# A change to a kernel

A Trainium2 kernel in Tile for eight cores. Each change is traced through the code before it is run; then its result is given, and at the end why.

## The inputs

From the reference program:

~~~python
kernel_name = 'mk_decoder_postln_d1_seqx_r4_ecc4c3'
~~~

The reference program's inputs, by name, type and shape, before any split over the cores:

~~~text
x: bfloat16 [32, 256, 256]
ctx_1024: bfloat16 [32, 120, 256]
fside_1xSxS2_0: bfloat16 [1, 256, 120]
L0_attn_Wq: bfloat16 [256, 256]
L0_attn_Wk: bfloat16 [16, 256]
L0_attn_Wv: bfloat16 [16, 256]
L0_xattn_W1: bfloat16 [256, 256]
L0_xattn_b1: bfloat16 [256]
L0_xattn_W2: bfloat16 [256, 256]
L0_xattn_b2: bfloat16 [256]
L0_ffn_Wg: bfloat16 [8, 256]
L0_ffn_W1: bfloat16 [8, 1024, 256]
L0_ffn_b1: bfloat16 [8, 1024]
L0_ffn_Wo: bfloat16 [256, 512]
L0_ffn_bo: bfloat16 [256]
~~~

## The kernel

This version passes the check below.

~~~python
import heapq
import concourse.bass as bass
import concourse.tile as tile
from concourse import mybir
BF = mybir.dt.bfloat16
F32 = mybir.dt.float32
ALU = mybir.AluOpType
ACTF = mybir.ActivationFunctionType
AX = mybir.AxisListType
ALL = [list(range(8))]
GROUPS = [[0, 1], [2, 3]]
TGS = [2 * len(bs) for bs in GROUPS]
NVS = [2 * t + 7 for t in TGS]
GOF = {b: (g, 2 * i) for g, bs in enumerate(GROUPS) for i, b in enumerate(bs)}
MESH = ("core_a", "core_b", "hbm")
def input_shard_spec():
    return {
        "x": (MESH, None, None),
        "ctx_1024": (MESH, None, None),
        "L0_ffn_W1": (MESH, None, None),
        "L0_ffn_b1": (MESH, None),
    }
def kernel(tc, ins, outs):
    nc = tc.nc
    x, ctxd, fside = ins["x"], ins["ctx_1024"], ins["fside_1xSxS2_0"]
    out = outs[0]
    from contextlib import ExitStack
    with ExitStack() as es:
        cp = es.enter_context(tc.sbuf_pool(name="cp", bufs=1))
        wp = es.enter_context(tc.sbuf_pool(name="wp", bufs=2))
        sp = es.enter_context(tc.sbuf_pool(name="sp", bufs=4))
        ps = es.enter_context(tc.psum_pool(name="ps", bufs=4))
        po = es.enter_context(tc.psum_pool(name="po", bufs=1))
        pm = es.enter_context(tc.psum_pool(name="pm", bufs=1))
        MT = ["m0"]
        x_n = [cp.tile([128, 2, 256], BF, name=f"x_n{b}") for b in range(4)]
        for b in range(4):
            nc.sync.dma_start(out=x_n[b][:], in_=x[b].rearrange("(p t) d -> p t d", t=2))
        wq_n = cp.tile([128, 2, 256], BF, name="wq_n")
        nc.scalar.dma_start(out=wq_n[:], in_=ins["L0_attn_Wq"].rearrange("(t p) d -> p t d", p=128))
        wkv_n = cp.tile([32, 256], BF, name="wkv_n")
        nc.scalar.dma_start(out=wkv_n[0:16, :], in_=ins["L0_attn_Wk"][:, :])
        nc.scalar.dma_start(out=wkv_n[16:32, :], in_=ins["L0_attn_Wv"][:, :])
        w1x = cp.tile([128, 2, 256], BF, name="w1x")
        nc.sync.dma_start(out=w1x[:], in_=ins["L0_xattn_W1"].rearrange("(t p) d -> p t d", p=128))
        w2x = cp.tile([128, 2, 256], BF, name="w2x")
        nc.sync.dma_start(out=w2x[:], in_=ins["L0_xattn_W2"].rearrange("(t p) d -> p t d", p=128))
        ctx_n = cp.tile([120, 4, 256], BF, name="ctx_n")
        nc.sync.dma_start(out=ctx_n[:], in_=ctxd.rearrange("b j d -> j b d"))
        fs = cp.tile([128, 2, 120], BF, name="fs")
        nc.sync.dma_start(out=fs[:], in_=fside[0].rearrange("(p t) j -> p t j", t=2))
        w1f = cp.tile([128, 8, 256], BF, name="w1f")
        nc.sync.dma_start(out=w1f[:], in_=ins["L0_ffn_W1"][0].rearrange("(k p) d -> p k d", p=128))
        wo_n = cp.tile([128, 2, 512], BF, name="wo_n")
        nc.sync.dma_start(out=wo_n[:], in_=ins["L0_ffn_Wo"].rearrange("(t p) d -> p t d", p=128))
        wg_n = cp.tile([8, 256], BF, name="wg_n")
        nc.sync.dma_start(out=wg_n[:], in_=ins["L0_ffn_Wg"][:, :])
        b1x = cp.tile([128, 2], BF, name="b1x")
        b2x = cp.tile([128, 2], BF, name="b2x")
        with nc.allow_non_contiguous_dma(reason="bias columns"):
            nc.sync.dma_start(out=b1x[:], in_=ins["L0_xattn_b1"].rearrange("(t p) -> p t", p=128))
            nc.sync.dma_start(out=b2x[:], in_=ins["L0_xattn_b2"].rearrange("(t p) -> p t", p=128))
        bo_b = cp.tile([128, 256], BF, name="bo_b")
        nc.sync.dma_start(out=bo_b[:], in_=ins["L0_ffn_bo"][:].partition_broadcast(128))
        ident = cp.tile([128, 128], BF, name="ident")
        nc.gpsimd.memset(ident[:], 0.0)
        nc.gpsimd.affine_select(out=ident[:], in_=ident[:], pattern=[[-1, 128]], compare_op=ALU.not_equal,
                                fill=1.0, base=0, channel_multiplier=1)
        negh = cp.tile([128, 8], F32, name="negh")
        nc.gpsimd.memset(negh[:], -0.5)
        mask = cp.tile([128, 8], F32, name="mask")
        nc.gpsimd.memset(mask[:], 1.0)
        nc.gpsimd.affine_select(out=mask[:], in_=mask[:], pattern=[[-16, 8]], compare_op=ALU.is_ge,
                                fill=0.0, base=0, channel_multiplier=1)
        nc.gpsimd.affine_select(out=mask[:], in_=mask[:], pattern=[[16, 8]], compare_op=ALU.is_ge,
                                fill=0.0, base=15, channel_multiplier=-1)
        upper = cp.tile([128, 128], BF, name="upper")
        nc.gpsimd.memset(upper[:], 1.0)
        nc.gpsimd.affine_select(out=upper[:], in_=upper[:], pattern=[[1, 128]], compare_op=ALU.is_gt,
                                fill=0.0, base=0, channel_multiplier=-1)
        ones = cp.tile([128, 128], BF, name="ones")
        nc.gpsimd.memset(ones[:], 1.0)
        one8 = cp.tile([128, 8], F32, name="one8")
        nc.gpsimd.memset(one8[:], 1.0)
        iota8 = cp.tile([128, 8], F32, name="iota8")
        nc.gpsimd.iota(iota8[:], pattern=[[1, 8]], base=0, channel_multiplier=0,
                       allow_small_or_imprecise_dtypes=True)
        iota512 = cp.tile([128, 8], F32, name="iota512")
        nc.gpsimd.iota(iota512[:], pattern=[[512, 8]], base=0, channel_multiplier=0,
                       allow_small_or_imprecise_dtypes=True)
        iotat = cp.tile([1, max(NVS)], F32, name="iotat")
        nc.gpsimd.iota(iotat[:], pattern=[[128, max(NVS)]], base=0, channel_multiplier=0,
                       allow_small_or_imprecise_dtypes=True)
        Xs = [nc.dram_tensor(f"Xs{g}", [8 * 512 + 128, 258], BF).ap() for g in range(2)]
        Ys = nc.dram_tensor("Ys", [NVS[0] * 128, 512], BF).ap()
        Cs = [nc.dram_tensor(f"Cs{g}", [TGS[g] * 256, 512], BF).ap() for g in range(2)]
        xg = [cp.tile([128, NVS[g], 258], BF, name=f"xg{g}") for g in range(2)]
        I32 = mybir.dt.int32
        nc.vector.memset(xg[0][:], 0.0)
        nc.gpsimd.memset(xg[0][:].bitcast(I32)[:, :, 128:129], 1 << 20)
        xs = [[cp.tile([128, 2, 258], BF, name=f"xs{b}_{k}") for k in range(2)] for b in range(4)]
        for b in range(4):
            for k in range(2):
                nc.gpsimd.memset(xs[b][k][:, :, 255:256], 1.0)
                nc.gpsimd.iota(xs[b][k][:].bitcast(I32)[:, :, 128:129], pattern=[[256, 2]],
                               base=256 * GOF[b][1] + k, channel_multiplier=2)
        def T(dst, src):
            nc.tensor.transpose(dst, src, ident[0:src.shape[0], 0:src.shape[0]])
        xT = [cp.tile([128, 2, 256], BF, name=f"xT{b}") for b in range(4)]
        def xpose(b):
            p = pm.tile([128, 2, 256], BF, name="p_t", tag=MT[0])
            for kt in range(2):
                for t in range(2):
                    T(p[:, kt, t * 128:(t + 1) * 128], x_n[b][:, t, kt * 128:(kt + 1) * 128])
            nc.vector.tensor_copy(xT[b][:], p[:])
        xpose(0)
        MT[0] = "m1"
        wqT = cp.tile([128, 2, 256], BF, name="wqT")
        p = pm.tile([128, 2, 256], BF, name="p_t", tag=MT[0])
        for kt in range(2):
            for mt in range(2):
                T(p[:, kt, mt * 128:(mt + 1) * 128], wq_n[:, mt, kt * 128:(kt + 1) * 128])
        nc.vector.tensor_copy(wqT[:], p[:])
        MT[0] = "m0"
        wvT = cp.tile([128, 2, 16], BF, name="wvT")
        wkr = cp.tile([128, 2, 8, 16], BF, name="wkr")
        p = pm.tile([128, 2, 32], BF, name="p_t", tag=MT[0])
        for kt in range(2):
            T(p[:, kt, :], wkv_n[:, kt * 128:(kt + 1) * 128])
        for kt in range(2):
            nc.vector.tensor_copy(wkr[:, kt], p[:, kt, 0:16].unsqueeze(1).to_broadcast([128, 8, 16]))
        nc.vector.tensor_copy(wvT[:], p[:, :, 16:32])
        qT = [cp.tile([128, 2, 256], BF, name=f"qT{b}") for b in range(4)]
        kT = [wp.tile([128, 8, 256], BF, name="kT", bufs=4) for b in range(4)]
        va = [cp.tile([128, 2, 17], BF, name=f"va{b}") for b in range(4)]
        def qkv(b):
            if b > 0:
                xpose(b)
            yield
            p = pm.tile([128, 2, 256], F32, name="p_t", tag=MT[0])
            for mt in range(2):
                for kt in range(2):
                    nc.tensor.matmul(p[:, mt, :], wqT[:, kt, mt * 128:(mt + 1) * 128], xT[b][:, kt, :],
                                     start=kt == 0, stop=kt == 1)
            nc.scalar.copy(qT[b][:], p[:])
            yield
            p = pm.tile([128, 256], F32, name="p_t", tag=MT[0])
            for kt in range(2):
                nc.tensor.matmul(p[:], wkr[:, kt].rearrange("p a b -> p (a b)"), xT[b][:, kt, :],
                                 start=kt == 0, stop=kt == 1)
            kr = wp.tile([128, 256], BF, name="kr")
            nc.vector.tensor_copy(kr[:], p[:])
            if b == 0:
                for j in range(8):
                    nc.vector.tensor_scalar(kT[b][:, j, :], kr[:], mask[:, j:j + 1], None, ALU.mult)
            else:
                nc.gpsimd.tensor_tensor(kT[b][:], kr[:].unsqueeze(1).to_broadcast([128, 8, 256]),
                                        mask[:].unsqueeze(2).to_broadcast([128, 8, 256]), ALU.mult)
            nc.gpsimd.memset(va[b][:, :, 16:17], 1.0)
            yield
            p = pm.tile([128, 2, 16], F32, name="p_t", tag=MT[0])
            for t in range(2):
                for kt in range(2):
                    nc.tensor.matmul(p[:, t, :], xT[b][:, kt, t * 128:(t + 1) * 128], wvT[:, kt, :],
                                     start=kt == 0, stop=kt == 1)
            nc.vector.tensor_copy(va[b][:, :, 0:16], p[:])
        def ln(z, outp, last=None):
            st = sp.tile([128, 2, 6], F32, name="st")
            mv = sp.tile([128, 2, 2], F32, name="mv")
            for t in range(2):
                nc.vector.bn_stats(st[:, t, :], z[:, t, :])
                nc.vector.bn_aggr(mv[:, t, :], st[:, t, :])
            rs = sp.tile([128, 2], F32, name="rs")
            ve = sp.tile([128, 2], F32, name="ve")
            nc.vector.tensor_scalar(ve[:], mv[:, :, 1], 1e-5, None, ALU.add)
            nc.gpsimd.tensor_tensor(rs[:], ve[:], negh[:, 0:2], ALU.pow)
            n = 256 if last is None else 255
            for t in range(2):
                nc.vector.tensor_scalar(outp[:, t, 0:n], z[:, t, 0:n], mv[:, t, 0:1], rs[:, t:t + 1],
                                        ALU.subtract, ALU.mult)
            if last is not None:
                for t in range(2):
                    nc.gpsimd.tensor_scalar(last[:, t:t + 1], z[:, t, 255:256], mv[:, t, 0:1], rs[:, t:t + 1],
                                            ALU.subtract, ALU.mult)
        x1 = [cp.tile([128, 2, 256], BF, name=f"x1_{b}") for b in range(4)]
        def attention(b):
            o = [po.tile([128, 16, 17], F32, name=f"o{t}", tag=f"o{t}") for t in range(2)]
            def pv(j, Ps):
                for mt in range(2):
                    for t in range(2):
                        for kt in range(2):
                            nc.tensor.matmul(o[t][:, mt * 8 + j, :], Ps[kt][:, mt, t * 128:(t + 1) * 128],
                                             va[b][:, kt, :], start=kt == 0, stop=kt == 1)
            prev = None
            for j in range(8):
                Ps = []
                for kt in range(2):
                    s = ps.tile([128, 2, 256], F32, name="s", tag="s")
                    nc.tensor.matmul(s[:], kT[b][:, j, kt * 128:(kt + 1) * 128], qT[b][:], start=True, stop=True)
                    P = wp.tile([128, 2, 256], BF, name="P", bufs=6)
                    nc.scalar.activation(P[:], s[:], ACTF.Exp, scale=0.25)
                    Ps.append(P)
                    if kt == 1 and prev is not None:
                        pv(j - 1, prev)
                    yield
                prev = Ps
            pv(7, prev)
            yield
            z = wp.tile([128, 2, 256], F32, name="z1", tag="z", bufs=4)
            for t in range(2):
                r = sp.tile([128, 16], F32, name="r16")
                nc.vector.reciprocal(r[:], o[t][:, :, 16])
                nc.vector.tensor_tensor(z[:, t, :].rearrange("p (h d) -> p h d", d=16), o[t][:, :, 0:16],
                                        r[:].unsqueeze(2).to_broadcast([128, 16, 16]), ALU.mult)
                nc.gpsimd.tensor_tensor(z[:, t, :], z[:, t, :], x_n[b][:, t, :], ALU.add)
            yield
            ln(z, x1[b])
        G = cp.tile([128, 2, 480], BF, name="G")
        mb = cp.tile([128, 4, 2, 120], F32, name="mb")
        def xprep():
            w2T = cp.tile([128, 2, 256], BF, name="w2T")
            p = pm.tile([128, 2, 256], BF, name="p_t", tag=MT[0])
            for kt in range(2):
                for mt in range(2):
                    T(p[:, kt, mt * 128:(mt + 1) * 128], w2x[:, mt, kt * 128:(kt + 1) * 128])
            nc.vector.tensor_copy(w2T[:], p[:])
            yield
            wcT = cp.tile([128, 2, 256], BF, name="wcT")
            p = pm.tile([128, 2, 256], F32, name="p_t", tag=MT[0])
            for it in range(2):
                for m in range(2):
                    nc.tensor.matmul(p[:, it, :], w1x[:, m, it * 128:(it + 1) * 128], w2T[:, m, :],
                                     start=m == 0, stop=m == 1)
            nc.vector.tensor_copy(wcT[:], p[:])
            yield
            wc = cp.tile([128, 2, 256], BF, name="wc")
            p = pm.tile([128, 2, 256], F32, name="p_t", tag=MT[0])
            for ot in range(2):
                for m in range(2):
                    nc.tensor.matmul(p[:, ot, :], w2T[:, m, ot * 128:(ot + 1) * 128], w1x[:, m, :],
                                     start=m == 0, stop=m == 1)
            nc.vector.tensor_copy(wc[:], p[:])
            yield
            bc = cp.tile([128, 2], F32, name="bc")
            p = pm.tile([128, 2], F32, name="p_t", tag=MT[0])
            for ot in range(2):
                for m in range(2):
                    nc.tensor.matmul(p[:, ot:ot + 1], w2T[:, m, ot * 128:(ot + 1) * 128], b1x[:, m:m + 1],
                                     start=m == 0, stop=m == 1)
            nc.vector.tensor_tensor(bc[:], p[:], b2x[:], ALU.add)
            bcr = cp.tile([128, 2, 128], BF, name="bcr")
            nc.vector.tensor_copy(bcr[:], bc[:].unsqueeze(2).to_broadcast([128, 2, 128]))
            yield
            ctxT = cp.tile([128, 2, 480], BF, name="ctxT")
            for kt in range(2):
                p = pm.tile([128, 480], BF, name="p_t", tag=MT[0])
                for b in range(4):
                    T(p[:, b * 120:(b + 1) * 120], ctx_n[:, b, kt * 128:(kt + 1) * 128])
                nc.vector.tensor_copy(ctxT[:, kt, :], p[:])
            yield
            kpT = cp.tile([128, 2, 480], BF, name="kpT")
            for ot in range(2):
                p = pm.tile([128, 480], F32, name="p_t", tag=MT[0])
                for kt in range(2):
                    nc.tensor.matmul(p[:], wcT[:, kt, ot * 128:(ot + 1) * 128], ctxT[:, kt, :],
                                     start=kt == 0, stop=kt == 1)
                nc.vector.tensor_scalar(kpT[:, ot, :], p[:], bc[:, ot:ot + 1], None, ALU.add)
            yield
            for it in range(2):
                p = pm.tile([128, 480], F32, name="p_t", tag=MT[0])
                for ot in range(2):
                    nc.tensor.matmul(p[:], wc[:, ot, it * 128:(it + 1) * 128], kpT[:, ot, :],
                                     start=ot == 0, stop=ot == 1)
                nc.vector.tensor_scalar(G[:, it, :], p[:], 1.0 / 16, None, ALU.mult)
            yield
            p = pm.tile([128, 4, 120], F32, name="p_t", tag=MT[0])
            for ot in range(2):
                nc.tensor.matmul(p[:].rearrange("p b j -> p (b j)"), bcr[:, ot, :], kpT[:, ot, :],
                                 start=ot == 0, stop=ot == 1)
            for t in range(2):
                nc.vector.scalar_tensor_tensor(mb[:, :, t, :], p[:], 1.0 / 16,
                                               fs[:, t, :].unsqueeze(1).to_broadcast([128, 4, 120]),
                                               ALU.mult, ALU.add)
        wall = cp.tile([128, 8, 2048], BF, name="wall")
        wgT = cp.tile([128, 2, 8], BF, name="wgT")
        woT = cp.tile([128, 4, 256], BF, name="woT")
        def fprep():
            w1c = cp.tile([128, 8, 256], BF, name="w1c")
            nc.gpsimd.tensor_tensor(w1c[:], w1f[:], w1f[:, :, 255:256].to_broadcast([128, 8, 256]), ALU.subtract)
            mine = cp.tile([128, 2, 1024], BF, name="mine")
            for kt in range(2):
                p = pm.tile([128, 8, 128], BF, name="p_t", tag=MT[0])
                for k in range(8):
                    T(p[:, k, :], w1c[:, k, kt * 128:(kt + 1) * 128])
                nc.vector.tensor_copy(mine[:, kt, :], p[:].rearrange("p a b -> p (a b)"))
                yield
            nc.sync.dma_start(out=mine[127:128, 1, :], in_=ins["L0_ffn_b1"][:, :])
            with tc.collective(replica_groups=ALL, shared_outs=[wall[:]], sems=1) as cc:
                (recv,) = cc.sems
                inc = cc.remote_dma_broadcast_einops(wall[:], mine[:].rearrange("p a b -> p (a b)"),
                                                     remote_sem=recv, repeat="R p f -> S p R f")
                cc.wait_inc(recv, inc, acquire=[wall[:]])
        def gprep():
            wgc = cp.tile([8, 256], BF, name="wgc")
            nc.gpsimd.tensor_tensor(wgc[:], wg_n[:], wg_n[:, 255:256].to_broadcast([8, 256]), ALU.subtract)
            p = pm.tile([128, 2, 8], BF, name="p_t", tag=MT[0])
            for kt in range(2):
                T(p[:, kt, :], wgc[:, kt * 128:(kt + 1) * 128])
            nc.vector.tensor_copy(wgT[:], p[:])
            yield
            p = pm.tile([128, 4, 256], BF, name="p_t", tag=MT[0])
            for k in range(4):
                for t in range(2):
                    T(p[:, k, t * 128:(t + 1) * 128], wo_n[:, t, k * 128:(k + 1) * 128])
            nc.vector.tensor_copy(woT[:], p[:])
        def transpose_tokens(dst, src):
            p = pm.tile([128, 2, 256], BF, name="p_t", tag=MT[0])
            for kt in range(2):
                for t in range(2):
                    T(p[:, kt, t * 128:(t + 1) * 128], src[:, t, kt * 128:(kt + 1) * 128])
            nc.vector.tensor_copy(dst[:], p[:])
        l255 = [cp.tile([128, 2], F32, name=f"l255_{b}") for b in range(4)]
        def xattn(b):
            x1T = wp.tile([128, 2, 256], BF, name="x1T")
            transpose_tokens(x1T, x1[b])
            p = pm.tile([128, 2, 120], F32, name="p_t", tag=MT[0])
            for t in range(2):
                for kt in range(2):
                    nc.tensor.matmul(p[:, t, :], x1T[:, kt, t * 128:(t + 1) * 128],
                                     G[:, kt, b * 120:(b + 1) * 120], start=kt == 0, stop=kt == 1)
            yield
            s2 = wp.tile([128, 2, 120], F32, name="s2")
            nm = sp.tile([128, 2], F32, name="nm")
            P2 = wp.tile([128, 2, 120], BF, name="P2")
            sm = sp.tile([128, 2], F32, name="sm")
            for t in range(2):
                nc.vector.tensor_tensor_reduce(s2[:, t, :], p[:, t, :], mb[:, b, t, :], -1.0, 3e38,
                                               ALU.add, ALU.min, nm[:, t:t + 1])
                nc.scalar.activation(P2[:, t, :], s2[:, t, :], ACTF.Exp, scale=-1.0, bias=nm[:, t:t + 1],
                                     accum_out=sm[:, t:t + 1])
            yield
            rm = sp.tile([128, 2], F32, name="rm")
            nc.vector.reciprocal(rm[:], sm[:])
            pt = pm.tile([120, 2, 128], BF, name="p_t", tag=MT[0])
            for t in range(2):
                T(pt[:, t, :], P2[:, t, :])
            P2T = wp.tile([120, 2, 128], BF, name="P2T")
            nc.vector.tensor_copy(P2T[:], pt[:])
            yield
            p = pm.tile([128, 2, 256], F32, name="p_t", tag=MT[0])
            for t in range(2):
                nc.tensor.matmul(p[:, t, :], P2T[:, t, :], ctx_n[:, b, :], start=True, stop=True)
            yield
            z = wp.tile([128, 2, 256], F32, name="z2", tag="z", bufs=4)
            for t in range(2):
                nc.vector.scalar_tensor_tensor(z[:, t, :], p[:, t, :], rm[:, t:t + 1], x1[b][:, t, :],
                                               ALU.mult, ALU.add)
            xsT = wp.tile([128, 2, 256], BF, name="xsT")
            ln(z, xs[b][0], last=l255[b])
            nc.vector.tensor_copy(xs[b][1][:, :, 0:255], xs[b][0][:, :, 0:255])
            yield
            transpose_tokens(xsT, xs[b][0])
            yield
            gate(b, xsT)
            rank(b)
            yield
            dispatch(b)
        x2b = [cp.tile([128, 2, 256], F32, name=f"x2b{b}") for b in range(4)]
        m8 = [cp.tile([128, TGS[g], 8], F32, name=f"m8_{g}") for g in range(2)]
        mi = [cp.tile([128, TGS[g], 8], mybir.dt.uint32, name=f"mi{g}") for g in range(2)]
        wts = [cp.tile([128, TGS[g], 2], F32, name=f"wts{g}") for g in range(2)]
        posi = [cp.tile([128, 2, TGS[g]], mybir.dt.uint32, name=f"posi{g}") for g in range(2)]
        erow = [cp.tile([1, NVS[g]], I32, name=f"erow{g}") for g in range(2)]
        ohall = [cp.tile([128, TGS[g], 8], BF, name=f"ohall{g}") for g in range(2)]
        emap = [cp.tile([1, NVS[g]], mybir.dt.int32, name=f"emap{g}") for g in range(2)]
        def gate(b, xsT):
            g, t0 = GOF[b]
            p = pm.tile([128, 2, 8], F32, name="p_t", tag=MT[0])
            for t in range(2):
                for kt in range(2):
                    nc.tensor.matmul(p[:, t, :], xsT[:, kt, t * 128:(t + 1) * 128], wgT[:, kt, :],
                                     start=kt == 0, stop=kt == 1)
            for t in range(2):
                nc.vector.max(m8[g][:, t0 + t, :], p[:, t, :])
                nc.vector.max_index(mi[g][:, t0 + t, :], m8[g][:, t0 + t, :], p[:, t, :])
        def rank(b):
            g, t0 = GOF[b]
            oh = wp.tile([128, 2, 2, 8], BF, name="oh")
            nc.vector.tensor_tensor(oh[:], iota8[:].unsqueeze(1).unsqueeze(1).to_broadcast([128, 2, 2, 8]),
                                    mi[g][:, t0:t0 + 2, 0:2].rearrange("p t k -> p k t").unsqueeze(3)
                                    .to_broadcast([128, 2, 2, 8]), ALU.is_equal)
            nc.vector.tensor_tensor(ohall[g][:, t0:t0 + 2, :], oh[:, 0], oh[:, 1], ALU.add)
            p = pm.tile([128, 2, 8], F32, name="p_t", tag=MT[0])
            nc.tensor.matmul(p[:].rearrange("p a b -> p (a b)"), upper[:],
                             ohall[g][:, t0:t0 + 2, :].rearrange("p a b -> p (a b)"),
                             start=True, stop=False, skip_group_check=True)
            for t in range(t0 + 1):
                lo = max(0, t + 1 - t0)
                nc.tensor.matmul(p[:, lo:, :], ones[:], ohall[g][:, t:t + 1, :].to_broadcast([128, 2 - lo, 8]),
                                 start=False, stop=t == t0, skip_group_check=True)
            slot = sp.tile([128, 2, 8], F32, name="slot")
            nc.vector.tensor_tensor(slot[:], p[:], iota512[:].unsqueeze(1).to_broadcast([128, 2, 8]), ALU.add)
            pr = sp.tile([128, 2, 2, 8], F32, name="pr")
            nc.vector.tensor_tensor(pr[:], oh[:], slot[:].unsqueeze(1).to_broadcast([128, 2, 2, 8]), ALU.mult)
            with nc.allow_low_precision(reason="small exact integers"):
                nc.vector.tensor_reduce(posi[g][:, :, t0:t0 + 2], pr[:], axis=AX.X, op=ALU.add)
            if g == 0:
                nc.gpsimd.tensor_copy(oh0[:, :, t0:t0 + 2, :], oh[:])
        scat = [[], []]
        oh0 = cp.tile([128, 2, TGS[0], 8], BF, name="oh0")
        posy = cp.tile([128, 2, TGS[0]], mybir.dt.uint32, name="posy")
        def gatherpos():
            TG = TGS[0]
            p = pm.tile([128, 8], F32, name="p_t", tag=MT[0])
            for t in range(TG):
                nc.tensor.matmul(p[:], ones[:], ohall[0][:, t, :], start=t == 0, stop=t == TG - 1)
            c0 = sp.tile([128, 8], F32, name="g0")
            nc.vector.tensor_scalar(c0[:], p[:], 63.5, 1073741824.0, ALU.add, ALU.add)
            cnt = sp.tile([128, 8], F32, name="g1")
            nc.vector.tensor_scalar(cnt[:], c0[:], -1073741824.0, None, ALU.add)
            inc = sp.tile([128, 8], F32, name="g2")
            nc.vector.tensor_tensor_scan(inc[:], one8[:], cnt[:], 0.0, ALU.mult, ALU.add)
            nc.vector.tensor_tensor(inc[:], inc[:], cnt[:], ALU.subtract)
            nc.vector.tensor_tensor(inc[:], inc[:], iota512[:], ALU.subtract)
            pr = sp.tile([128, 2, TG, 8], F32, name="g3", bufs=1)
            nc.vector.tensor_tensor(pr[:].rearrange("p k t e -> p (k t) e"), oh0[:].rearrange("p k t e -> p (k t) e"),
                                    inc[:].unsqueeze(1).to_broadcast([128, 2 * TG, 8]), ALU.mult)
            pf = sp.tile([128, 2, TG], F32, name="g4")
            nc.vector.tensor_reduce(pf[:], pr[:], axis=AX.X, op=ALU.add)
            nc.vector.tensor_tensor(posy[:], pf[:], posi[0][:], ALU.add)
        def dispatch(b):
            g, t0 = GOF[b]
            for t in range(2):
                for k in range(2):
                    d = nc.gpsimd.indirect_dma_start(
                        out=Xs[g][:, :],
                        out_offset=bass.IndirectOffsetOnAxis(ap=posi[g][:, k, t0 + t:t0 + t + 1], axis=0),
                        in_=xs[b][k][:, t, :], in_offset=None,
                        bounds_check=8 * 512 - 1, oob_is_err=False)
                    for o in scat[g]:
                        tc.declare_no_dep(d.ins, o, reason="slots of two pairs differ")
                    scat[g].append(d.ins)
        def tilemap(g):
            TG, NV = TGS[g], NVS[g]
            p = pm.tile([128, 8], F32, name="p_t", tag=MT[0])
            for t in range(TG):
                nc.tensor.matmul(p[:], ones[:], ohall[g][:, t, :], start=t == 0, stop=t == TG - 1)
            c0 = sp.tile([1, 8], F32, name="c0")
            nc.vector.tensor_scalar(c0[:], p[0:1, :], 63.5, 1073741824.0, ALU.add, ALU.add)
            cnt = sp.tile([1, 8], F32, name="cnt")
            nc.vector.tensor_scalar(cnt[:], c0[:], -1073741824.0, None, ALU.add)
            inc = sp.tile([1, 8], F32, name="inc")
            nc.vector.tensor_tensor_scan(inc[:], one8[0:1, :], cnt[:], 0.0, ALU.mult, ALU.add)
            ge = sp.tile([1, NV, 8], F32, name="ge", bufs=2)
            nc.vector.tensor_tensor(ge[:], iotat[:, 0:NV].unsqueeze(2).to_broadcast([1, NV, 8]),
                                    inc[:].unsqueeze(1).to_broadcast([1, NV, 8]), ALU.is_ge)
            ef = sp.tile([1, NV], F32, name="ef")
            nc.vector.tensor_reduce(ef[:], ge[:], axis=AX.X, op=ALU.add)
            nc.vector.tensor_scalar(emap[g][:], ef[:], 7.0, 2048.0, ALU.min, ALU.mult)
            gb = sp.tile([1, NV, 8], F32, name="gb", bufs=2)
            nc.vector.tensor_tensor(gb[:], ge[:], cnt[:].unsqueeze(1).to_broadcast([1, NV, 8]), ALU.mult)
            bf = sp.tile([1, NV], F32, name="bf")
            nc.vector.tensor_reduce(bf[:], gb[:], axis=AX.X, op=ALU.add)
            r0 = sp.tile([1, NV], F32, name="r0")
            nc.vector.scalar_tensor_tensor(r0[:], ef[:], 512.0, iotat[:, 0:NV], ALU.mult, ALU.add)
            r1 = sp.tile([1, NV], F32, name="r1")
            nc.vector.tensor_tensor(r1[:], r0[:], bf[:], ALU.subtract)
            nc.vector.tensor_scalar(erow[g][:], r1[:], 4096.0, None, ALU.min)
        def load(g, v):
            row = nc.values_load(erow[g][0:1, v:v + 1], engines=[mybir.EngineType.SP],
                                 min_val=0, max_val=4096,
                                 skip_runtime_bounds_check_because="the row is clamped to the spare tile")
            ld = nc.sync.dma_start(out=xg[g][:, v, :], in_=Xs[g][bass.ds(row, 128), :])
            for o in scat[g]:
                tc.add_manual_dep(ld.ins, o.name,
                                  mybir.DependencyInfo(mybir.DependencyClass.Sync, mybir.DependencyReason.DATA),
                                  reason="all scatters land first")
        def weights(g):
            TG = TGS[g]
            d = sp.tile([128, TG, 8], F32, name="d8")
            nc.vector.tensor_tensor(d[:], m8[g][:], m8[g][:, :, 0:1].to_broadcast([128, TG, 8]), ALU.subtract)
            eg = sp.tile([128, TG, 8], F32, name="eg")
            nc.scalar.activation(eg[:], d[:], ACTF.Exp)
            zs = sp.tile([128, TG], F32, name="zs")
            nc.vector.tensor_reduce(zs[:], eg[:], axis=AX.X, op=ALU.add)
            us = sp.tile([128, TG], F32, name="us")
            nc.vector.tensor_tensor(us[:], eg[:, :, 0], eg[:, :, 1], ALU.add)
            dn = sp.tile([128, TG], F32, name="dn")
            nc.vector.scalar_tensor_tensor(dn[:], zs[:], 1e-9, us[:], ALU.mult, ALU.add)
            rd = sp.tile([128, TG], F32, name="rd")
            nc.vector.reciprocal(rd[:], dn[:])
            nc.vector.scalar_tensor_tensor(wts[g][:], eg[:, :, 0:2], 0.5, rd[:].unsqueeze(2).to_broadcast([128, TG, 2]),
                                           ALU.mult, ALU.mult)
            sc = sp.tile([128, TG], F32, name="sc")
            nc.vector.tensor_tensor(sc[:], us[:], rd[:], ALU.mult)
            for bb, b in enumerate(GROUPS[g]):
                for t in range(2):
                    q = sc[:, 2 * bb + t:2 * bb + t + 1]
                    nc.vector.scalar_tensor_tensor(x2b[b][:, t, 0:255], bo_b[:, 0:255], q, xs[b][0][:, t, 0:255],
                                                   ALU.mult, ALU.add)
                    nc.vector.scalar_tensor_tensor(x2b[b][:, t, 255:256], bo_b[:, 255:256], q, l255[b][:, t:t + 1],
                                                   ALU.mult, ALU.add)
        wflat = wall[:].rearrange("p e f -> p (e f)")
        xgTs = {}
        def prep(items):
            p = ps.tile([128, 2, 2, 128], BF, name="pT", tag="s")
            xgT = wp.tile([128, 2, 2, 128], BF, name="xgT", bufs=3)
            for i, (g, v) in enumerate(items):
                for kt in range(2):
                    T(p[:, i, kt, :], xg[g][:, v, kt * 128:(kt + 1) * 128])
                xgTs[(g, v)] = xgT[:, i]
            nc.scalar.copy(xgT[:, 0:len(items)], p[:, 0:len(items)])
        def expert(g, v):
            xgT = xgTs.pop((g, v))
            h = [ps.tile([128, 512], F32, name=f"h{c}", tag="s") for c in range(2)]
            off = nc.values_load(emap[g][0:1, v:v + 1], engines=[mybir.EngineType.PE],
                                 min_val=0, max_val=7 * 2048,
                                 skip_runtime_bounds_check_because="the map is clamped to the last expert")
            for c in (1, 0):
                for kt in range(2):
                    w0 = kt * 1024 + c * 512
                    nc.tensor.matmul(h[c][:], xgT[:, kt, :],
                                     wflat[:, w0:w0 + 7 * 2048 + 512][:, bass.ds(off, 512)],
                                     start=kt == 0, stop=kt == 1)
            th = wp.tile([128, 512], BF, name="th")
            nc.scalar.activation(th[:], h[1][:], ACTF.Tanh, scale=0.5)
            u = wp.tile([128, 512], BF, name="u", bufs=4)
            nc.vector.scalar_tensor_tensor(u[:], th[:], 1.0, h[0][:], ALU.add, ALU.mult)
            if g == 0:
                nc.sync.dma_start(out=Ys[v * 128:(v + 1) * 128, :], in_=u[:])
                return
            d = nc.gpsimd.indirect_dma_start(
                out=Cs[g][:, :],
                out_offset=bass.IndirectOffsetOnAxis(ap=xg[g][:].bitcast(I32)[:, v, 128:129], axis=0),
                in_=u[:], in_offset=None, bounds_check=TGS[g] * 256 - 1, oob_is_err=False)
            for o in cscat[g]:
                tc.declare_no_dep(d.ins, o, reason="every pair has a row of its own")
            cscat[g].append(d.ins)
        cscat = [[], []]
        res = [cp.tile([128, 2, 256], BF, name=f"res{b}") for b in range(4)]
        every = [wp.tile([128, 8, 512], BF, name="every", bufs=2) for b in range(4)]
        def combine(b):
            g, t0 = GOF[b]
            z = wp.tile([128, 2, 256], F32, name="z3", tag="z", bufs=4)
            for t in range(2):
                tt = t0 + t
                c = wp.tile([128, 2, 512], BF, name="cg", bufs=3)
                if g == 0:
                    for k in range(2):
                        nc.gpsimd.indirect_dma_start(
                            out=c[:, k, :], out_offset=None, in_=Ys[:, :],
                            in_offset=bass.IndirectOffsetOnAxis(ap=posy[:, k, tt:tt + 1], axis=0),
                            bounds_check=NVS[0] * 128 - 1, oob_is_err=False)
                else:
                    ld = nc.sync.dma_start(out=c[:], in_=Cs[g].rearrange("(t p k) d -> t p k d", p=128, k=2)[tt])
                for o in cscat[g] if g else ():
                    tc.add_manual_dep(ld.ins, o.name,
                                      mybir.DependencyInfo(mybir.DependencyClass.Sync, mybir.DependencyReason.DATA),
                                      reason="all rows land first")
                gt = ps.tile([128, 4, 128], F32, name="gt", tag="s")
                for k in range(2):
                    dg = wp.tile([128, 128], BF, name="dg", bufs=4)
                    nc.vector.tensor_scalar(dg[:], ident[:], wts[g][:, tt, k:k + 1], None, ALU.mult)
                    for m in range(4):
                        nc.tensor.matmul(gt[:, m, :], c[:, k, m * 128:(m + 1) * 128], dg[:],
                                         start=(k == 0 and m == 0), stop=k == 1, skip_group_check=True)
                gts = wp.tile([128, 4, 128], BF, name="gts")
                nc.scalar.copy(gts[:], gt[:])
                p = pm.tile([128, 256], F32, name="p_t", tag=MT[0])
                for k in range(4):
                    nc.tensor.matmul(p[:], gts[:, k, :], woT[:, k, :], start=k == 0, stop=k == 3)
                nc.vector.tensor_tensor(z[:, t, :], p[:], x2b[b][:, t, :], ALU.add)
            ln(z, res[b])
            with tc.collective(replica_groups=ALL, shared_outs=[every[b][:]], sems=1) as cc:
                (recv,) = cc.sems
                inc = cc.remote_dma_broadcast_einops(every[b][:], res[b][:].rearrange("p a b -> p (a b)"),
                                                     remote_sem=recv, repeat="R p f -> S p R f")
                cc.wait_inc(recv, inc, acquire=[every[b][:]])
        def store(b):
            nc.sync.dma_start(out=out.rearrange("(r b) (p t) d -> b p r (t d)", b=4, t=2)[b], in_=every[b][:])
        def each(fn, *args):
            for a in args:
                fn(*a)
                yield
        def chain(*gens):
            for gen in gens:
                yield from gen
        def merge(*streams):
            heap = [(t, i, dt, gen, tag) for i, (gen, t, dt, tag) in enumerate(streams)]
            heapq.heapify(heap)
            while heap:
                t, i, dt, gen, tag = heapq.heappop(heap)
                if tag:
                    MT[0] = tag
                if next(gen, 0) is None:
                    heapq.heappush(heap, (t + dt, i, dt, gen, tag))
        def run(gen, tag):
            MT[0] = tag
            for _ in gen:
                pass
        def loads(g):
            for v in range(NVS[g]):
                load(g, v)
        def zfill():
            for g in range(2):
                for c in range(3):
                    nc.sync.dma_start(out=Xs[g][c * 1408:(c + 1) * 1408].rearrange("(p v) d -> p (v d)", p=128),
                                      in_=xg[0][:, 0:11, :].rearrange("p v d -> p (v d)"))
        def moe():
            items = [(0, v) for v in range(NVS[0])] + [(1, v) for v in range(NVS[1])]
            pairs = [items[i:i + 2] for i in range(0, len(items), 2)]
            prep(pairs[0])
            for i, pair in enumerate(pairs):
                if i + 1 < len(pairs):
                    prep(pairs[i + 1])
                for it in pair:
                    expert(*it)
                    if it == (0, 12):
                        MT[0] = "m0"
                        weights(0)
                        gatherpos()
                    if it == (1, 5):
                        MT[0] = "m0"
                        combine(0)
                    if it == (1, 8):
                        MT[0] = "m1"
                        combine(1)
                    if it == (1, 10):
                        weights(1)
        run(qkv(0), "m0")
        zfill()
        merge((attention(0), 0, .5, None), (attention(1), 9, .5, None), (attention(2), 18, .5, None),
              (attention(3), 27, .5, None),
              (qkv(1), 0.5, .9, "m1"), (qkv(2), 3, .9, "m0"), (xprep(), 5, .9, "m1"), (gprep(), 12, .9, "m1"),
              (qkv(3), 8, .9, "m0"), (fprep(), 8, 1, "m0"),
              (xattn(0), 11.1, 1.3, "m0"), (xattn(1), 20.1, 1.3, "m1"), (xattn(2), 29.1, 1.3, "m0"),
              (xattn(3), 38.1, 1.3, "m1"),
              (each(tilemap, (0,)), 33.1, 1, "m1"), (each(loads, (0,)), 33.2, 1, None))
        MT[0] = "m1"
        tilemap(1)
        loads(1)
        moe()
        MT[0] = "m0"
        combine(2)
        MT[0] = "m1"
        combine(3)
        for b in range(4):
            store(b)
~~~

## The check

Each version is built for the chip and then run in the instruction-level simulator with its race detector on. The run must end, and the outputs must be finite and agree with the reference within bounds. A version can fail by a data race, a semaphore race, a deadlock, NaN or inf, wrong values, a read of memory that it has not written, or a refusal by the build. The simulator fills memory that was never written with NaN and refuses most reads of bytes that still belong to an earlier tile. Tile gives a tile its slot at its first write; tiles of one tag take their slots in the order in which the code first writes them, while other ready work may be reordered; a deadlock over slots is found when the kernel is built.

## Change 1, to the kernel above

~~~diff
--- before.py
+++ after.py
@@ -131,7 +131,8 @@
             nc.vector.tensor_copy(wkr[:, kt], p[:, kt, 0:16].unsqueeze(1).to_broadcast([128, 8, 16]))
         nc.vector.tensor_copy(wvT[:], p[:, :, 16:32])
         qT = [cp.tile([128, 2, 256], BF, name=f"qT{b}") for b in range(4)]
-        kT = [wp.tile([128, 8, 256], BF, name="kT", bufs=4) for b in range(4)]
+        kT2 = [wp.tile([128, 2, 8, 256], BF, name="kT", tag="slot8k", bufs=4) for _ in range(2)]
+        kT = [kT2[b // 2][:, b % 2] for b in range(4)]
         va = [cp.tile([128, 2, 17], BF, name=f"va{b}") for b in range(4)]
         def qkv(b):
             if b > 0:
@@ -154,7 +155,7 @@
                 for j in range(8):
                     nc.vector.tensor_scalar(kT[b][:, j, :], kr[:], mask[:, j:j + 1], None, ALU.mult)
             else:
-                nc.gpsimd.tensor_tensor(kT[b][:], kr[:].unsqueeze(1).to_broadcast([128, 8, 256]),
+                nc.gpsimd.tensor_tensor(kT[b], kr[:].unsqueeze(1).to_broadcast([128, 8, 256]),
                                         mask[:].unsqueeze(2).to_broadcast([128, 8, 256]), ALU.mult)
             nc.gpsimd.memset(va[b][:, :, 16:17], 1.0)
             yield
@@ -527,7 +528,7 @@
             u = wp.tile([128, 512], BF, name="u", bufs=4)
             nc.vector.scalar_tensor_tensor(u[:], th[:], 1.0, h[0][:], ALU.add, ALU.mult)
             if g == 0:
-                nc.sync.dma_start(out=Ys[v * 128:(v + 1) * 128, :], in_=u[:])
+                ystore.append(nc.sync.dma_start(out=Ys[v * 128:(v + 1) * 128, :], in_=u[:]))
                 return
             d = nc.gpsimd.indirect_dma_start(
                 out=Cs[g][:, :],
@@ -537,8 +538,9 @@
                 tc.declare_no_dep(d.ins, o, reason="every pair has a row of its own")
             cscat[g].append(d.ins)
         cscat = [[], []]
+        ystore = []
         res = [cp.tile([128, 2, 256], BF, name=f"res{b}") for b in range(4)]
-        every = [wp.tile([128, 8, 512], BF, name="every", bufs=2) for b in range(4)]
+        every = [wp.tile([128, 8, 512], BF, name="every", tag="slot8k", bufs=4) for b in range(4)]
         def combine(b):
             g, t0 = GOF[b]
             z = wp.tile([128, 2, 256], F32, name="z3", tag="z", bufs=4)
@@ -607,11 +609,13 @@
                     nc.sync.dma_start(out=Xs[g][c * 1408:(c + 1) * 1408].rearrange("(p v) d -> p (v d)", p=128),
                                       in_=xg[0][:, 0:11, :].rearrange("p v d -> p (v d)"))
         def moe():
-            items = [(0, v) for v in range(NVS[0])] + [(1, v) for v in range(NVS[1])]
-            pairs = [items[i:i + 2] for i in range(0, len(items), 2)]
+            pairs = [[(g, v) for v in range(v0, min(v0 + 2, NVS[g]))] for g in range(2) for v0 in range(0, NVS[g], 2)]
             prep(pairs[0])
             for i, pair in enumerate(pairs):
                 if i + 1 < len(pairs):
+                    if pairs[i + 1][0] == (1, 0):
+                        with tc.issue_after(ystore[-1].ins):
+                            loads(1)
                     prep(pairs[i + 1])
                 for it in pair:
                     expert(*it)
@@ -619,10 +623,10 @@
                         MT[0] = "m0"
                         weights(0)
                         gatherpos()
-                    if it == (1, 5):
+                    if it == (1, 3):
                         MT[0] = "m0"
                         combine(0)
-                    if it == (1, 8):
+                    if it == (1, 5):
                         MT[0] = "m1"
                         combine(1)
                     if it == (1, 10):
@@ -638,7 +642,6 @@
               (each(tilemap, (0,)), 33.1, 1, "m1"), (each(loads, (0,)), 33.2, 1, None))
         MT[0] = "m1"
         tilemap(1)
-        loads(1)
         moe()
         MT[0] = "m0"
         combine(2)
~~~

### Trace

1. The hunks, in order.
 - `kT`: four tiles of 4,096 bytes per partition become two `kT2` tiles of 2·8·256·2 = 8,192 bytes, tag `slot8k`, four slots. `kT[b]` is now a view.
 - `qkv`: the Pool write takes `kT[b]` without `[:]`.
 - `expert`: the store into `Ys` is kept in `ystore`.
 - `every`: moves to tag `slot8k`, `bufs=4`.
 - `moe`: `pairs` no longer cross groups; `loads(1)` moves inside `tc.issue_after(ystore[-1].ins)`.
 - `combine(0)` moves from (1, 8)'s predecessor (1, 5) to (1, 3), and `combine(1)` from (1, 8) to (1, 5).
 - The earlier `loads(1)` call goes.

2. Space. The old tags took 4·4,096 + 2·8,192 = 32,768 bytes per partition. The new one takes 4·8,192 = 32,768. `every` is 8·512·2 = 8,192, so both shapes fill a slot exactly. The sum does not grow.

3. Views. `kT2[b // 2][:, b % 2]` has shape [128, 8, 256]: b=0 gives tile 0 half 0, b=1 tile 0 half 1, b=2 tile 1 half 0, b=3 tile 1 half 1. The readers use `kT[b][:, j, kt * 128:(kt + 1) * 128]`, a [128, 128] stationary operand with a unit step. For b=0 the eight vector writes go to `kT[b][:, j, :]`, all of j 0..7. For b=1..3 the Pool instruction fills [128, 8, 256] from SBUF inputs into SBUF, so no PSUM operand arises. Taking a view before the first write is also what `wflat = wall[:].rearrange(...)` does, with `wall` written only later in `fprep`; the view is symbolic there too. Every half is written before its attention reads it.

4. Does sharing a tile between b=0 and b=1 let Pool overwrite what PE reads? `qkv(1)` writes bytes 4,096..8,191 while `attention(0)` reads bytes 0..4,095 of the same tile. The bytes are disjoint. If the dependency were kept for the whole tile, the Pool write would only wait for matmuls already traced before it, and these wait only for `kT[0]` and `qT[0]`, both from `qkv(0)`. Neither reading gives a cycle.

5. Slots of `slot8k`. First writes in code order: `kT2[0]` in `qkv(0)`, `kT2[1]` in `qkv(2)`, then `every[0]`, `every[1]`, `every[2]`, `every[3]` in `combine(0)`..`combine(3)`. The first four take four fresh slots. `every[2]` needs a release of `kT2[0]`, whose last readers are the matmuls of `attention(0)` and `attention(1)`. `every[3]` needs `kT2[1]` (attention 2 and 3) or another released slot. All these readers are traced in the merge, before `moe()`, and wait for no `every` tile. The former arrangement made `every[2]` wait for `store(0)`, coded later; that dependence is gone. The slot wait closes.

6. Can a faster core broadcast into a slot where a slower core still reads `kT2[0]`? The target is declared by `shared_outs=[every[b][:]]`, and the language gives collectives ready signals that peers wait for. A core's grant of its `every[2]` region comes under that tile's slot allocation, which waits for the release of the earlier tile. The earlier version had the same duty, with the store DMA of `every[0]` as last reader; now the last readers are matmuls, which the release covers as accessors. The inside of the collective is not printed, so nothing on the lines shows a race.

7. The pairs. `TGS` = [4, 4], `NVS` = [15, 15]. Per group: (0,1), (2,3), ..., (12,13), (14): eight lists, 16 in all. Index 7 is [(0, 14)], index 8 is [(1, 0), (1, 1)]. For a single item `prep` transposes into `p[:, 0]` and copies `p[:, 0:1]` to `xgT[:, 0:1]`; half 1 is neither read nor copied. All 30 items are prepared and consumed once. `xgT` has three buffers, with at most two pairs live.

8. The moved loads. At i=7 the next pair starts with (1, 0), so `loads(1)` is traced before `prep(pairs[8])` and before `expert(0, 14)`. By then experts (0, 0)..(0, 13) are traced, so `ystore` has 14 entries and `ystore[-1]` is the store of v=13; the list is not empty. `ystore = []` runs before `moe()`, and the `.ins` attribute is the one used on `ld` in `load`. Every first read of `xg[1]`, by `prep` of (1, 0) and by the offset of `expert(1, v)`, follows in code the loads that fill 258 columns of each v. `erow[1]` is written by `tilemap(1)`, still ahead of `moe()`.

9. Can the added order deadlock? The SP instructions of `loads(1)` queue behind the store of v=13. That store waits for `u` of expert (0, 13), which needs `xg[0]`, `wall`, `emap[0]` and slots of tag `s`. None needs `xg[1]`. The loads also wait for all of `scat[1]`, Pool scatters from `xattn(2)` and `xattn(3)`, which need no later SP instruction. On PE, `prep` of (1, 0) precedes expert (0, 14): this holds 14 back until the first group-1 loads arrive, but those wait for 13, not 14. The store of 14 may stand behind the 15 loads in SP order; they do not wait for it. No cycle appears.

10. PSUM tag `s`, four banks. Near the border the order is `pT` for (1, 0), h1 and h0 of (0, 14), `pT` for (1, 2), and so on. Each `pT` is freed by one ScalarE copy, each h pair by tanh and the vector product; h is freed without any later tile of the tag. `combine(0)` inserts two `gt` tiles after expert (1, 3); each waits for its gathers and is freed by `nc.scalar.copy(gts...)`. The sequence is acyclic.

11. Earlier combines. `combine(0)` at (1, 3) reads `Ys`, `posy`, `wts[0]`, `x2b[0]`. The stores v=0..14 are all traced by (0, 14); `weights(0)` and `gatherpos()` ran at (0, 12). The gather reads `Ys[:, :]`, overlapping every store, so the tracked DRAM dependency orders it; the Trainium skill says one queue orders no DMAs, and here the wait comes from completion. `combine(1)` at (1, 5) has the same inputs, with `x2b[1]` for `x2b[0]`. `combine(2)` and `combine(3)` still follow `weights(1)` and every entry of `cscat[1]`. The `cg` tag has three buffers, each used and freed in order.

12. Weighing. The arithmetic is untouched: the same rows, weights and experts. The riskiest new access is the remote write of `every[2]` into the bytes of `kT2[0]`; `shared_outs=[every[b][:]]` together with the slot release closes it. The next is the SP order from `issue_after`, closed by the store of 13 needing nothing of group 1. The forecast is that the version passes.

Verdict before the run: it passes the check (chance of passing: 85 in 100).

### Result

The version passed the check.

## Why change 1 passed

A near version produced NaN or inf:

~~~text
concourse.bass_interp.WorkerFailure: Worker process crashed during simulation: 1 (exit code 1), 2 (exit code 1), 3 (exit code 1), 4 (exit code 1), 5 (exit code 1), 6 (exit code 1), 7 (exit code 1), 8 (exit code 1)
Worker 1 raised bass_rust.NonfiniteError: pT_1775 has 32768 nan elements, 50%
(The other workers' errors are in this exception's `raised`, and on stderr.)
~~~

From that version to this one:

~~~diff
--- before.py
+++ after.py
@@ -610,15 +610,14 @@
                                       in_=xg[0][:, 0:11, :].rearrange("p v d -> p (v d)"))
         def moe():
-            items = [(0, v) for v in range(NVS[0])] + [(1, v) for v in range(NVS[1])]
-            pairs = [items[i:i + 2] for i in range(0, len(items), 2)]
+            pairs = [[(g, v) for v in range(v0, min(v0 + 2, NVS[g]))] for g in range(2) for v0 in range(0, NVS[g], 2)]
             prep(pairs[0])
             for i, pair in enumerate(pairs):
                 if i + 1 < len(pairs):
+                    if pairs[i + 1][0] == (1, 0):
+                        with tc.issue_after(ystore[-1].ins):
+                            loads(1)
                     prep(pairs[i + 1])
                 for it in pair:
                     expert(*it)
-                    if it == (0, NVS[0] - 1):
-                        with tc.issue_after(ystore[-1].ins):
-                            loads(1)
                     if it == (0, 12):
                         MT[0] = "m0"
~~~

The place most easily broken is the moved `loads(1)`. `xg[1]` has no memset (the two memsets of `xg` both write `xg[0]`), so its loads must precede, in code, the first `prep` that transposes it.

The line that keeps this right is `if pairs[i + 1][0] == (1, 0):`, placed before `prep(pairs[i + 1])`. It fires because the new `pairs` never mix groups: eight lists per group, the eighth being (0, 14) alone and the ninth starting with (1, 0). Tile orders a read after the writes traced before it, and the check says that memory never written is NaN.

In the near version `items[i:i + 2]` paired (0, 14) with (1, 0), and `prep` of that pair ran one trip ahead, before `expert(0, 12)`. `loads(1)` came only after `expert(0, 14)`. The message fits exactly: `pT` is [128, 2, 2, 128], 65,536 elements, and item (1, 0) is one half, 32,768, the "50%".

The ordering under `issue_after` closes too: the last store then is that of v=13, which needs nothing from group 1. `every` and `kT2` both take 8,192 bytes per slot, and the readers of `kT2` need no later `every`.

The trace in hindsight. No step's conclusion is false. Step 4's "only" is too strong: the matmuls that read `kT[0]` also wait for PSUM slots of tag `s`, which the Exp activations free, and this adds no cycle. Steps 7 and 8 decided it: the pairs stay within a group, and the loads are traced ahead of the first `prep` that reads `xg[1]`, with 14 stores in `ystore`. The near version's NaN is the very failure that step 8 excludes.

Step 6 rested on the collective's inside, which is not printed; the pass settles it for the simulator's detector, and for the chip it is not run. The pass also settles step 9's SP order, step 10's slot order and step 4's shared `kT2` tile, as far as the build and simulator test them. No second fault was named.

To carry over. When loads are moved later in a software-pipelined loop, list the prefetch trip that first reads each loaded tile, including a pair that straddles two groups, and check that the loads are traced before it.
